# A change to a kernel

A Trainium2 kernel in raw Bass. Each change is traced through the code before it is run; then its result is given, and at the end why.

## The inputs

From the reference program:

~~~python
kernel_name = 'mk_gnn_preln_d2_gnn_r8_747c07'
~~~

The reference program's inputs, by name, type and shape:

~~~text
x: float32 [12500, 64]
src: int32 [200000]
dst: int32 [200000]
edge_attr_64: float32 [200000, 64]
L0_gnn_W_l: float32 [64, 256]
L0_gnn_b_l: float32 [256]
L0_gnn_W_r: float32 [64, 256]
L0_gnn_b_r: float32 [256]
L0_gnn_W_e: float32 [64, 256]
L0_gnn_att: float32 [4, 64]
L0_gnn_bias: float32 [64]
L0_gnn_gamma: float32 [64]
L0_gnn_beta: float32 [64]
L1_gnn_w_l: float32 [64, 64]
L1_gnn_w_r: float32 [64, 64]
L1_gnn_b: float32 [64]
~~~

## The kernel

This version passes the check below. Parts that the changes do not touch are left out, as marked.

~~~python
import numpy as np
N, E, F, H = 12500, 200000, 64, 4
NB = 98
# ... lines 4 to 10 stand in the diff
MC = H * WC
AC = 265
CH = NS * 128 // 32
BIGNEG = -1.0e30
# ... lines 15 to 21 stand in the diff
    def sb(name, shape, dt=f32):
        return nc.alloc_sbuf_tensor(name, shape, dt).ap()
    def dram(name, shape, dt=f32):
        return nc.dram_tensor(name, shape, dt, kind="Internal").ap()
# ... lines 26 to 35 stand in the diff
    Wb = sb("Wb", [1, 2, MC])
    a8 = sb("a8", [128, MC])
    REP = sb("REP", [128, 256 + 192])
    W2 = sb("W2", [128, F])
    Wl2 = sb("Wl2", [128, 2, F])
    Wb5 = sb("Wb5", [5, F])
    ones = sb("ones", [1, 128])
# ... lines 43 to 63 stand in the diff
    class Tick:
        def __init__(self, name):
            self.s, self.n = nc.alloc_semaphore(name), 0
        def on(self, ins, k=1):
            ins.then_inc(self.s, k)
            self.n += k
            return ins
# ... lines 71 to 78 stand in the diff
        nsem[0] += 1
        return Tick(f"d{nsem[0]}")
    def dma(eng, o, i, t):
        t.on(eng.dma_start(o, i), 16)
    def v(ins):
        sv.on(ins)
        sv.wait(V)
    def barrier():
        nc.all_engine_barrier()
    def bc(ap, shape):
        return ap.to_broadcast(shape)
    dW, dC, dX, dT = dsem(), dsem(), dsem(), dsem()
    X03, X3 = (t.rearrange("p (b f) -> p b f", f=F) for t in (X0, X))
    dma(S, X03, x.rearrange("(b p) f -> p b f", p=128), dX)
    dma(A, C, cst, dC)
# ... lines 94 to 96 left out
    def by_head(t, rows):
        return t[rows, :].rearrange("p (h c) -> p h c", c=WC)
    Wz4, Wr4 = by_head(Wz, slice(0, 128)), by_head(Wr, slice(0, 65))
    a84 = by_head(a8, slice(0, 128))
    Wb4 = Wb.rearrange("p t (h c) -> p t h c", c=WC)
    dma(S, REP, rep, dW)
    dma(S, Wz4[0:64, :, 0:F], w_l.rearrange("k (h f) -> k h f", f=F), dW)
    dma(S, Wz4[64:128, :, 0:F], w_e.rearrange("k (h f) -> k h f", f=F), dW)
    dma(S, Wr4[0:64, :, 0:F], w_r.rearrange("k (h f) -> k h f", f=F), dW)
    dma(S, Wb4[:, 0, :, 0:F], b_l.rearrange("(o h f) -> o h f", o=1, f=F), dW)
    dma(S, Wb4[:, 1, :, 0:F], b_r.rearrange("(o h f) -> o h f", o=1, f=F), dW)
    dma(S, W2[0:64, :], v_l, dW)
    dma(S, W2[64:128, :], v_r, dW)
    for h in range(H):
        dma(S, Wl2[(h % 2) * 64:(h % 2) * 64 + 64, h // 2, :], w_l[:, h * F:(h + 1) * F], dW)
    dma(S, Wb5[0:4, :], b_l.rearrange("(h f) -> h f", f=F), dW)
# ... lines 113 to 119 stand in the diff
    sg.on(Q.memset(pad, -5.0))
    dK = dsem()
    sg.wait(S)
    dma(S, keyD[:, 0:1], pad, dK)
    dma(S, keyD[:, NS * 128 + 1:NS * 128 + 2], pad, dK)
# ... lines 125 to 131 stand in the diff
    v(V.memset(prow[:, 0:1], 0.0))
    sv.wait(P)
    sg.wait(P)
    for c in range(4):
        w = min(512, NT - 512 * c)
        sp.on(P.matmul(PS[:, c, 0:w], ones, prow[:, 512 * c:512 * c + w], start=True, stop=True))
    sp.wait(A)
    for c in range(4):
        w = min(512, NT - 512 * c)
        sa.on(A.copy(TB[:, 512 * c:512 * c + w], PS[:, c, 0:w]))
    sa.wait(V)
    cnt, bst, b128, eoff, bcl = (sm[:, i, 0:13] for i in range(5))
    for k in range(13):
        v(V.tensor_scalar(CMP, TB[:, 0:NT], sidx[:, k:k + 1], None, ALU.is_le))
# ... lines 146 to 151 left out
    tI = sb("tI", [128, 3, 13], i32)
# ... lines 153 to 155 left out
    sv.wait(Q, S)
    dG, dB = dsem(), dsem()
    dI = AL[:, 0:NS].bitcast(i32).rearrange("p (k e) -> p k e", e=128)
    sI = AL[:, NS:2 * NS].bitcast(i32).rearrange("p (k e) -> p k e", e=128)
    for k in range(13):
        for o, t in ((dI, dst_t), (sI, src_t)):
            dG.on(Q.indirect_dma_start(o[:, k, :], None, t,
                                       bass.IndirectOffsetOnAxis(tI[:, 0, k:k + 1], 0)), 16)
    with nc.allow_non_contiguous_dma(reason="two small tables, once"):
        for r in range(2):
# ... lines 166 to 172 stand in the diff
    SF = BIG[:, NS:2 * NS]
    DF = BIG[:, 2 * NS:3 * NS].rearrange("p (k e) -> p k e", e=128)
    V1, V2 = BIG[:, 3 * NS:4 * NS], BIG[:, 4 * NS:5 * NS]
    v(V.tensor_copy(SF, AL[:, NS:2 * NS].bitcast(i32)))
    v(V.tensor_copy(BIG[:, 2 * NS:3 * NS], AL[:, 0:NS].bitcast(i32)))
    for k in range(13):
# ... lines 179 to 184 stand in the diff
    v(V.tensor_scalar(V2, V1, -1.0, None, ALU.add))
    sv.wait(S)
    dma(S, keyD[:, 1:1 + NS * 128].rearrange("o (k p e) -> (o p) k e", p=128, e=128),
        V2.rearrange("p (k e) -> p k e", e=128), dK)
    MR, MS = BIG[:, 5 * NS:6 * NS], BIG[:, 6 * NS:7 * NS].bitcast(i32)
    for which, frm, to in ((0, RELf, MR), (1, SF, MS)):
        for k in range(13):
            bk = which * 4 + k // 4
            sp.on(P.transpose(PS[:, bk, (k % 4) * 128:(k % 4) * 128 + 128], frm[:, k * 128:k * 128 + 128], ident))
        sp.wait(V)
        for q in range(4):
# ... lines 196 to 202 stand in the diff
    dK.wait(S)
# ... lines 204 to 210 stand in the diff
        v(V.tensor_reduce(lin[0:n], prod[0:n], AX.X, ALU.add))
        v(V.tensor_scalar(w4[:, :, 64], lin[0:n], 0.2, None, ALU.mult))
        v(V.tensor_scalar(w4[:, :, 65], lin[0:n], -0.2, None, ALU.mult))
    v(V.tensor_scalar(a84[:, :, 0:F], attv, 0.8, None, ALU.mult))
    v(V.tensor_tensor(Wb4[:, 0, :, 0:F], Wb4[:, 0, :, 0:F], Wb4[:, 1, :, 0:F], ALU.add))
# ... lines 216 to 218 left out
    v(V.tensor_copy(Wr[64:65, :], Wb[:, 0, :]))
    v(V.tensor_copy(Wzs, Wz))
    v(V.tensor_tensor(Wzs[0:64, :], Wzs[0:64, :], Wr[0:64, :], ALU.add))
    v(V.tensor_scalar(Wl2, Wl2, 0.25, None, ALU.mult))
    v(V.tensor_scalar(Wb5[0:4, :], Wb5[0:4, :], 0.25, None, ALU.mult))
    def layernorm_relu(xin, hout, scr, t0):
# ... lines 225 to 239 left out
        v(V.tensor_tensor(hout, hout, bc(rstd.unsqueeze(2), [128, NB, F]), ALU.mult))
    dX.wait(V)
    H0 = AL[:, 0:NB * F]
    H03 = H0.rearrange("p (b f) -> p b f", f=F)
    layernorm_relu(X03, H03, SCR, 8)
    sv.wait(S, P)
    dH = dsem()
    dma(S, hD.rearrange("(b p) f -> p b f", p=128), H03, dH)
    barrier()
# ... lines 249 to 378 stand in the diff
    dD = dsem()
    kf = keyD[0, :]
    for h in range(4):
        rows = bass.AP(kf.tensor, 0, [[CH, 32], [1, CH + 2]])
        dma(S, D[h:128:4, :], rows, dD)
    AL4 = AL.rearrange("p (j c h) -> p c j h", c=52, h=4)
    dE.wait(V)
    v(V.tensor_copy(LM.rearrange("p (c j h) -> p c j h", j=32, h=4), AL4))
    sv.wait(P)
    def move(q, o, i):
        if q % 2:
            sa.on(A.copy(o, i))
# ... lines 391 to 409 left out
    row = zall.rearrange("p s a f -> p (s a f)")
# ... lines 411 to 453 left out
    LM4 = LM.rearrange("p (j c h) -> p c j h", c=52, h=4)
    for q in range(26):
# ... lines 456 to 461 left out
        for r in range(4):
            c = 4 * k + r
            sp.on(P.transpose(PS[:, q % 4, r * 128:r * 128 + 128], frm[:, c * 128:c * 128 + 128], ident))
        sp.wait(A if q % 2 else V)
# ... lines 466 to 541 stand in the diff
    ACC = BIG[:, 0:NB * AC].rearrange("p (b c) -> p b c", c=AC)
    es3 = LM[:, 0:NB * F].rearrange("p (b f) -> p b f", f=F)
    den, Mx, ct = ACC[:, :, 256:260], ACC[:, :, 260:264], ACC[:, :, 264]
    SM = sm
    rc, ac1 = SM[:, 0, :], SM[:, 1, :]
    def sm4(k):
        return SM[:, k:k + 4, :].rearrange("p k b -> p (k b)").rearrange("p (b h) -> p b h", h=4)
    as4, w4 = sm4(2), sm4(6)
    v(V.tensor_scalar(rc, ct, 1.0, None, ALU.max))
    v(V.reciprocal(rc, rc))
    v(V.tensor_scalar(ac1, ct, 1.0, -1.0, ALU.min, ALU.add))
# ... lines 553 to 596 stand in the diff
    v(V.tensor_tensor(as4, as4, w4, ALU.subtract))
    sv.wait(A)
    sa.on(A.activation(Mx, Mx, ACT.Exp))
    sa.on(A.activation(as4, as4, ACT.Exp))
    sa.wait(V)
    v(V.tensor_tensor(den, den, Mx, ALU.mult))
    v(V.tensor_tensor(den, den, as4, ALU.add))
    v(V.tensor_scalar(w4, den, 1e-16, None, ALU.add))
    v(V.reciprocal(w4, w4))
# ... lines 606 to 668 stand in the diff
    YC, SQ = BIG[:, 0:NB * F], BIG[:, NB * F:2 * NB * F]
    YC3, SQ3 = (t.rearrange("p (b f) -> p b f", f=F) for t in (YC, SQ))
    gam, bet, b1 = REP[:, 256:320], REP[:, 320:384], REP[:, 384:448]
    part, mu, sc = rb[:, 0, 0:F], rb[:, 1, 0:F], rb[:, 2, 0:F]
    def total(t3, to, scale):
        v(V.tensor_reduce(part, t3.rearrange("p b f -> p f b"), AX.X, ALU.add))
# ... lines 675 to 677 left out
        v(V.tensor_scalar(to, PS[:, 0, 0:F], scale, None, ALU.mult))
    def whole(ap):
        return bc(ap.unsqueeze(1), [128, NB, F])
    v(V.tensor_scalar(Y3[:, NB - 1, :], Y3[:, NB - 1, :], padm, None, ALU.mult))
    total(Y3, mu, 1.0 / N)
# ... lines 683 to 693 left out
    v(V.tensor_tensor(sc, sc, gam, ALU.mult))
    v(V.tensor_tensor(YC3, YC3, whole(sc), ALU.mult))
    v(V.tensor_tensor(YC3, YC3, whole(bet), ALU.add))
    v(V.tensor_scalar(YC, YC, 0.0, None, ALU.max))
    dX.wait(V)
    v(V.tensor_tensor(X, X, YC, ALU.add))
    Z2 = BIG[:, 2 * NB * F:4 * NB * F].rearrange("p (b c) -> p b c", c=128)
    layernorm_relu(X3, YC3, SQ, 8)
    dH2 = dsem()
    sv.wait(S)
    dma(S, h2D.rearrange("(b p) f -> p b f", p=128), YC3, dH2)
    v(V.memset(Z2[:, :, 0:F], 0.0))
    v(V.tensor_copy(Z2[:, :, F:128], YC3))
    dH2.wait(S, Q)
# ... lines 708 to 781 stand in the diff
    from concourse import mybir
    from concourse.bass_utils import run_bass_kernel_spmd
    a = {k: np.asarray(t) for k, t in inputs.items()}
    src, dst = a["src"], a["dst"]
    more = NT * 128 - E
    arrays = {
        "x": np.concatenate([a["x"], np.zeros((NP - N, F), np.float32)]),
        "src_t": np.concatenate([src, np.zeros(more, np.int32)]).reshape(NT, 128),
        "dst_t": np.concatenate([dst, np.full(more, -(1 << 20), np.int32)]).reshape(NT, 128),
        "dfirst": np.ascontiguousarray(dst[::128]).reshape(1, NT),
        "ea": np.concatenate([a["edge_attr_64"], np.zeros((more, F), np.float32)]),
        "w_l": a["L0_gnn_W_l"], "b_l": a["L0_gnn_b_l"], "w_r": a["L0_gnn_W_r"], "b_r": a["L0_gnn_b_r"],
        "w_e": a["L0_gnn_W_e"],
        "rep": np.tile(np.concatenate([a["L0_gnn_att"].reshape(-1), a["L0_gnn_gamma"], a["L0_gnn_beta"],
                                       a["L1_gnn_b"]])[None, :], (128, 1)),
        "bias": a["L0_gnn_bias"],
        "v_l": np.ascontiguousarray(a["L1_gnn_w_l"].T), "v_r": np.ascontiguousarray(a["L1_gnn_w_r"].T),
# ... lines 799 to 805 stand in the diff
    aps = [nc.dram_tensor(k, t.shape, mybir.dt.from_np(t.dtype), kind="ExternalInput").ap() for k, t in arrays.items()]
    out = nc.dram_tensor("out", (NP, F), mybir.dt.float32, kind="ExternalOutput").ap()
    build(nc, *aps, out)
    r = run_bass_kernel_spmd(nc, [arrays], core_ids=[0])
    return r.results[0]["out"][:N]
~~~

## The check

Each version is built for the chip and then run in the instruction-level simulator with its race detector on. The run must end, and the outputs must be finite and agree with the reference within bounds. A version can fail by a data race, a semaphore race, a deadlock, NaN or inf, wrong values, a read of memory that it has not written, or a refusal by the build. The simulator fills memory that was never written with NaN and refuses most reads of bytes that still belong to an earlier tile. The race detector takes semaphore waits and drains, with what follows from them, as order. Queue order serves between TensorE's matmuls and transposes, except in the row-tile case below; on another engine it does not order a compute instruction's write after an earlier compute instruction's read, whatever the distance. It also counts as data races, when nothing orders them, two engines on one PSUM bank and 32-partition quadrant, reads included; two matmuls from different row tiles of one tiling mode into one bank and quadrant; and two Pool instructions in which different Q7 cores both read or both write the same 16 partitions, the cores being counted from each operand's start partition. A wait on an engine's compute instruction covers its earlier compute instructions. Most reads of SBUF or PSUM bytes last written under another tensor's name are refused, padding included.

## Change 1, to the kernel above

~~~diff
--- before.py
+++ after.py
@@ -4,7 +4,7 @@
 NP = NB * 128
 NT = 1563
 NS = 1664
-G = 32
+G = 128
 NIT = NS // G
 NHALF = NS // 16
 WC = 66
@@ -15,7 +15,7 @@
 def build(nc, x, src_t, dst_t, dfirst, ea, w_l, b_l, w_r, b_r, w_e, rep, bias, v_l, v_r, cst, trow, out):
     import concourse.bass as bass
     from concourse import mybir
-    f32, i32 = mybir.dt.float32, mybir.dt.int32
+    f32, bf16, i32 = mybir.dt.float32, mybir.dt.bfloat16, mybir.dt.int32
     ALU, ACT, AX = mybir.AluOpType, mybir.ActivationFunctionType, mybir.AxisListType
     ds = bass.ds
     V, A, P, Q, S = nc.vector, nc.scalar, nc.tensor, nc.gpsimd, nc.sync
@@ -26,10 +26,11 @@
     BIG = sb("BIG", [128, 98 * AC + 16])
     AL = sb("AL", [128, NS * 4])
     LM = sb("LM", [128, NS * 4])
-    X0, SCR = BIG[:, 12000:12000 + NB * F], BIG[:, 18300:18300 + NB * F]
+    X0, SCR = BIG[:, 13000:13000 + NB * F], BIG[:, 19300:19300 + NB * F]
     X = AL[:, 0:NB * F]
-    C = sb("C", [128, 128 + 128 + 13 + 1])
+    C = sb("C", [128, 128 + 128 + 13 + 2])
     ident, iota, sidx, padm = C[:, 0:128], C[:, 128:256], C[:, 256:269], C[:, 269:270]
+    pidx = C[:, 270:271]
     Wz = sb("Wz", [128, MC])
     Wzs = sb("Wzs", [128, MC])
     Wr = sb("Wr", [65, MC])
@@ -43,21 +44,23 @@
     allone = sb("allone", [128, 128])
     zall = sb("zall", [128, 16, 2, F])
     zo = sb("zo", [128, 2, 256])
-    tmp = sb("tmp", [128, 2, MC])
-    oh = sb("oh", [128, 3, 128])
+    tmp = sb("tmp", [128, MC])
+    oh = sb("oh", [128, 2, 4, 128])
+    ohT = sb("ohT", [128, 2, 4, 128])
     mS = sb("mS", [128, 2, 16], i32)
     mR = sb("mR", [128, 2, 16])
+    alq = sb("alq", [128, 2, 64])
     bT = sb("bT", [1, NS], i32)
-    eT = sb("eT", [1, NS], i32)
     sm = sb("sm", [128, 16, NB])
     rb = sb("rb", [128, 8, AC])
-    exst = sb("exst", [128, 2, 64])
+    rB = rb.rearrange("p s c -> p (s c)")[:, 0:2048].bitcast(bf16).rearrange("p (h s e) -> p h s e", h=2, e=128)
     PS = nc.alloc_psum_tensor("PS", [128, 8, 512], f32).ap()
     hD = dram("hD", [NP, F])
     h2D = dram("h2D", [NP, F])
     keyD = dram("keyD", [1, NS * 128 + 2])
     metaS = dram("metaS", [NHALF, 128, 16], i32)
     metaR = dram("metaR", [NHALF, 128, 16])
+    relD = dram("relD", [NHALF, 16 * 128], bf16)
     tabD = dram("tabD", [2, NS], i32)
     hsD = dram("hsD", [NS // 4, 128, 4 * F])
     eaD = dram("eaD", [128, NB * F])
@@ -71,8 +74,23 @@
         def wait(self, *engines):
             for e in engines:
                 e.wait_ge(self.s, self.n)
-    def take(eng, sem, k=1):
-        eng.wait_ge(sem, k).then_inc(sem, -k)
+    class Flow:
+        def __init__(self, name):
+            self.s, self.n, self.eng = nc.alloc_semaphore(name), 0, None
+        def take(self, eng, k=1):
+            assert self.eng in (None, eng)
+            self.eng = eng
+            self.n += k
+            eng.wait_ge(self.s, self.n)
+        def close(self):
+            if self.n:
+                self.eng.wait_ge(self.s, self.n).then_inc(self.s, -self.n)
+            self.n, self.eng = 0, None
+    def take1(eng, sem):
+        eng.wait_ge(sem, 1).then_inc(sem, -1)
+    def close(*flows):
+        for f in flows:
+            f.close()
     sv, sa, sp, sg = Tick("sv"), Tick("sa"), Tick("sp"), Tick("sg")
     nsem = [0]
     def dsem():
@@ -113,7 +131,6 @@
     dma(S, Wb5[4:5, :], bias.rearrange("(o f) -> o f", o=1), dW)
     sg.on(Q.memset(ones, 1.0))
     sg.on(Q.memset(allone, 1.0))
-    sg.on(Q.memset(rb[:, :, 264:265], 1.0))
     sg.on(Q.memset(a84[:, :, 64:65], 1.0))
     sg.on(Q.memset(a84[:, :, 65:66], -1.0))
     pad = zall[0:1, 0, 0, 0:1]
@@ -125,7 +142,7 @@
     TB, CMP = BIG[:, 0:2048], BIG[:, 2048:2048 + NT]
     dT.wait(V)
     dC.wait(V, P)
-    prow, fbi = LM[0:1, 1600:1600 + NT], eT[0:1, 0:NT]
+    prow, fbi = LM[0:1, 1600:1600 + NT], LM[0:1, 3200:3200 + NT].bitcast(i32)
     v(V.tensor_scalar(fbi, bT[0:1, 0:NT], 7, None, ALU.arith_shift_right))
     v(V.tensor_copy(prow, fbi))
     v(V.tensor_tensor(prow, prow, TR, ALU.add))
@@ -166,7 +183,6 @@
             dma(S, tabD[r, :].rearrange("(k p) -> p k", p=128), tI[:, 1 + r, :], dB)
     dB.wait(S)
     dma(S, bT, tabD[0:1, :], dB)
-    dma(S, eT, tabD[1:2, :], dB)
     dB.wait(S, V, P)
     dG.wait(V)
     REL = BIG[:, 0:NS].rearrange("p (k e) -> p k e", e=128)
@@ -179,6 +195,11 @@
         sv.on(V.tensor_scalar(REL[:, k, :], DF[:, k, :], b128[:, k:k + 1], None, ALU.subtract))
     sv.wait(V, P)
     RELf, DFf = BIG[:, 0:NS], BIG[:, 2 * NS:3 * NS]
+    RB = BIG[:, 7 * NS:7 * NS + NS // 2].bitcast(bf16)
+    v(V.tensor_copy(RB, RELf))
+    sv.wait(S)
+    dM = dsem()
+    dma(S, relD.rearrange("(k a) (b e) -> (a b) k e", a=8, e=128), RB.rearrange("p (k e) -> p k e", e=128), dM)
     v(V.tensor_scalar(V1, RELf, 0.0, None, ALU.is_ge))
     v(V.scalar_tensor_tensor(V2, RELf, 127.0, V1, ALU.is_le, ALU.mult))
     v(V.scalar_tensor_tensor(V1, DFf, 1.0, V2, ALU.add, ALU.mult))
@@ -196,7 +217,6 @@
             w = min(512, NS - 512 * q)
             sv.on(V.tensor_copy(to[:, 512 * q:512 * q + w], PS[:, which * 4 + q, 0:w]))
     sv.wait(S)
-    dM = dsem()
     dma(S, metaR.rearrange("a p c -> p a c"), MR.rearrange("p (a c) -> p a c", c=16), dM)
     dma(S, metaS.rearrange("a p c -> p a c"), MS.rearrange("p (a c) -> p a c", c=16), dM)
     dM.wait(S)
@@ -204,7 +224,7 @@
     dW.wait(V, P)
     sg.wait(V)
     lin = sm[:, 5, 0:4]
-    prod = tmp[:, 0, 0:256].rearrange("p (h f) -> p h f", f=F)
+    prod = tmp[:, 0:256].rearrange("p (h f) -> p h f", f=F)
     attv = REP[:, 0:256].rearrange("p (h f) -> p h f", f=F)
     def extend(w4, n):
         v(V.tensor_tensor(prod[0:n], w4[:, :, 0:F], attv[0:n], ALU.mult))
@@ -249,130 +269,168 @@
     hT = zo.rearrange("p t c -> p (t c)")[0:65, :].rearrange("p (t c) -> p t c", c=128)
     sv.on(V.memset(hT[64:65, :, :], 1.0))
     sv.wait(P)
-    xr_t, xr_c, xr_m, xr_o = [], [], [], []
-    for b in range(NB):
-        if b >= 2:
-            P.wait_ge(sa.s, xr_c[b - 2])
-        sp.on(P.transpose(PS[0:64, b % 2, 0:128], H03[:, b, :], ident))
-        xr_t.append(sp.n)
-        A.wait_ge(sp.s, sp.n)
-        if b >= 4:
-            A.wait_ge(sp.s, xr_m[b - 4])
-        sa.on(A.copy(hT[0:64, b % 4, :], PS[0:64, b % 2, 0:128]))
-        xr_c.append(sa.n)
-        P.wait_ge(sa.s, sa.n)
-        if b >= 2:
-            P.wait_ge(sv.s, xr_o[b - 2])
-        sp.on(P.matmul(PS[:, 2 + b % 2, 0:MC], hT[:, b % 4, :], Wr, start=True, stop=True))
-        xr_m.append(sp.n)
-        V.wait_ge(sp.s, sp.n)
-        sv.on(V.tensor_copy(BIG[:, b * MC:(b + 1) * MC], PS[:, 2 + b % 2, 0:MC]))
-        xr_o.append(sv.n)
+    at = {}
+    for b in range(NB + 1):
+        if b < NB:
+            if b >= 2:
+                P.wait_ge(sa.s, at["copy", b - 2])
+            sp.on(P.transpose(PS[0:64, b % 2, 0:128], H03[:, b, :], ident))
+            if b >= 4:
+                A.wait_ge(sp.s, at["mul", b - 4])
+            sp.wait(A)
+            sa.on(A.copy(hT[0:64, b % 4, :], PS[0:64, b % 2, 0:128]))
+            at["copy", b] = sa.n
+        if b >= 1:
+            b -= 1
+            P.wait_ge(sa.s, at["copy", b])
+            if b >= 4:
+                P.wait_ge(sv.s, at["out", b - 4])
+            sp.on(P.matmul(PS[:, 2 + b % 4, 0:MC], hT[:, b % 4, :], Wr, start=True, stop=True))
+            at["mul", b] = sp.n
+            sp.wait(V)
+            sv.on(V.tensor_copy(BIG[:, b * MC:(b + 1) * MC], PS[:, 2 + b % 4, 0:MC]))
+            at["out", b] = sv.n
     v(V.memset(LM, 0.0))
     dH.wait(S, Q)
     barrier()
     def sems(name, n):
         return [nc.alloc_semaphore(f"{name}{i}") for i in range(n)]
-    hs, es, st, ms, mr, mf = sems("hs", 8), sems("es", 16), sems("st", 4), sems("ms", 2), sems("mr", 2), sems("mf", 2)
-    ef, t_rdy, zo_rdy, oh_rdy, ea_rdy, m_rdy, dv_done, c_stt, c_acc, go = sems("p1_", 10)
+    def flows(name, n):
+        return [Flow(f"{name}{i}") for i in range(n)]
+    NQ = G // 4
+    hs = sems("hs", 8)
     assert [q.num for q in hs] == list(range(hs[0].num, hs[0].num + 8))
+    es, st, ms, mr, mb, mf = flows("es", 4), flows("st", 4), flows("ms", 2), flows("mr", 2), flows("mb", 2), flows("mf", 2)
+    ef, t_rdy, zo_rdy, oh_rdy, ea_rdy, m_rdy, dv_done, c_acc, go, fin = flows("p1_", 10)
     Q.inc_swdge_sem(hs, [64] * 8, mode="add")
     for q in st:
-        S.sem_inc(q, 16)
+        S.sem_inc(q.s, 16)
     for q in mf:
-        S.sem_inc(q, 1)
-    S.sem_inc(ef, 16)
-    S.sem_inc(dv_done, 2)
-    S.sem_inc(c_acc, 1)
-    barrier()
-    def load_meta(i, half, src=True):
-        take(S, mf[half])
-        row = ds(i * 2 + half, 1)
-        S.dma_start(mR[:, half, :], metaR[row, :, :].rearrange("a p c -> (a p) c")).then_inc(mr[half], 16)
+        S.sem_inc(q.s, 1)
+    S.sem_inc(ef.s, 4)
+    S.sem_inc(dv_done.s, 3)
+    S.sem_inc(c_acc.s, 1)
+    barrier()
+    def load_meta(i, half, src=True, turned=True):
+        p = half % 2
+        mf[p].take(S)
+        row = ds(i * (G // 16) + half, 1)
+        S.dma_start(mR[:, p, :], metaR[row, :, :].rearrange("a p c -> (a p) c")).then_inc(mr[p].s, 16)
         if src:
-            S.dma_start(mS[:, half, :], metaS[row, :, :].rearrange("a p c -> (a p) c")).then_inc(ms[half], 16)
-    def table(eng, tab, i, name, top):
-        regs = [eng.alloc_register(f"{name}{j}") for j in range(G)]
-        for q in range(0, G, 16):
-            eng.load(regs[q:q + 16], tab[0:1, ds(i * G + q, 16)])
-        return regs, top
-    def value(eng, t, j):
-        return eng.snap(t[0][j], donate=True, min_val=0, max_val=t[1])
-    def onehot(j, sem):
-        half = j // 16
-        if j % 16 == 0:
-            take(V, mr[half], 16)
-        V.tensor_scalar(oh[:, j % 3, :], iota, mR[:, half, j % 16:j % 16 + 1], None, ALU.is_equal).then_inc(sem, 1)
-    LM3 = LM
+            S.dma_start(mS[:, p, :], metaS[row, :, :].rearrange("a p c -> (a p) c")).then_inc(ms[p].s, 16)
+        if turned:
+            S.dma_start(rB[:, p, :, :].rearrange("p s e -> p (s e)"),
+                        relD[row, :].rearrange("a c -> (a c)").partition_broadcast(128)).then_inc(mb[p].s, 16)
+    class Table:
+        def __init__(self, eng, tab, i, name, top):
+            self.eng, self.tab, self.i, self.top = eng, tab, i, top
+            self.regs = [eng.alloc_register(f"{name}{j}") for j in range(16)]
+        def __call__(self, j):
+            if j % 16 == 0:
+                self.eng.load(self.regs, self.tab[0:1, ds(self.i * G + j, 16)])
+            return self.eng.snap(self.regs[j % 16], min_val=0, max_val=self.top)
+    def onehots(q):
+        p = (q // 4) % 2
+        if q % 4 == 0:
+            mr[p].take(V, 16)
+        k = q % 4
+        return V.tensor_tensor(oh[:, q % 2, :, :], bc(iota.unsqueeze(1), [128, 4, 128]),
+                               bc(mR[:, p, 4 * k:4 * k + 4].unsqueeze(2), [128, 4, 128]), ALU.is_equal)
+    def onehots_turned(q):
+        p = (q // 4) % 2
+        if q % 4 == 0:
+            mb[p].take(V, 16)
+        k = q % 4
+        return V.tensor_scalar(ohT[:, q % 2, :, :], rB[:, p, 4 * k:4 * k + 4, :], pidx, None, ALU.is_equal)
     with nc.Fori(0, NIT) as i:
-        et = table(S, eT, i, "e", NT * 128 - 128)
+        et = Table(S, tabD[1:2, :], i, "e", NT * 128 - 128)
         for j in range(G):
-            if j in (0, 8):
-                load_meta(i, j // 8)
-            take(S, ef)
-            S.dma_start(zall[:, j % 16, 1, :], ea[ds(value(S, et, j), 128), :]).then_inc(es[j % 16], 16)
+            if j == 0:
+                load_meta(i, 0)
+            if j % 16 == 8 and j + 8 < G:
+                load_meta(i, j // 16 + 1)
+            if j % 4 == 0:
+                ef.take(S)
+            S.dma_start(zall[:, j % 16, 1, :], ea[ds(et(j), 128), :]).then_inc(es[(j // 4) % 4].s, 16)
         for j in range(G):
+            q = j // 4
             if j % 16 == 0:
-                Q.inc_swdge_sem(hs[j // 4:j // 4 + 4], [64] * 4, mode="sub")
-                Q.sem_inc(go, 1)
-                take(Q, ms[j // 16], 16)
+                Q.inc_swdge_sem(hs[q % 8:q % 8 + 4], [64] * 4, mode="sub")
+                Q.sem_inc(go.s, 1)
+                ms[(j // 16) % 2].take(Q, 16)
             if j % 4 == 0:
-                take(Q, st[(j % 16) // 4], 16)
+                st[q % 4].take(Q, 16)
             Q.indirect_dma_start(zall[:, j % 16, 0, :], None, hD,
-                                 bass.IndirectOffsetOnAxis(mS[:, j // 16, j % 16:j % 16 + 1], 0)
-                                 ).then_inc(hs[j // 4], 16)
-        pt = table(P, bT, i, "pb", NB - 1)
-        def turn(j):
-            if j % 16 == 0:
-                take(P, go)
+                                 bass.IndirectOffsetOnAxis(mS[:, (j // 16) % 2, j % 16:j % 16 + 1], 0)
+                                 ).then_inc(hs[q % 8], 16)
+        pt = Table(P, bT, i, "pb", NB - 1)
+        def turn(p):
+            for j in (2 * p, 2 * p + 1):
+                if j % 16 == 0:
+                    take1(P, go.s)
+                if j % 4 == 0:
+                    P.wait_ge(hs[(j // 4) % 8], 64)
+                    es[(j // 4) % 4].take(P, 64)
+                ins = P.transpose(PS[:, p % 2, (j % 2) * 128:(j % 2) * 128 + 128],
+                                  zall[:, j % 16, :, :].rearrange("p t f -> p (t f)"), ident)
+            ins.then_inc(t_rdy.s, 1)
+        def products(j):
+            o = oh[:, (j // 4) % 2, j % 4, :]
             if j % 4 == 0:
-                P.wait_ge(hs[j // 4], 64)
-            take(P, es[j % 16], 16)
-            ins = P.transpose(PS[:, j % 2, 0:128], zall[:, j % 16, :, :].rearrange("p t f -> p (t f)"), ident)
-            take(P, oh_rdy)
-            P.transpose(PS[:, j % 2, 128:256], oh[:, j % 3, :], ident).then_inc(t_rdy, 1)
-        def products(j):
-            take(P, dv_done)
-            P.matmul(PS[:, 4 + j % 2, 0:F], oh[:, j % 3, :], zall[:, j % 16, 1, :],
-                     start=True, stop=True).then_inc(ea_rdy, 1)
-            take(P, zo_rdy)
-            k = P.matmul(PS[:, 2 + j % 2, 0:MC], zo[:, j % 2, 0:128], Wz, start=True, stop=False)
-            k.then_inc(ef, 1)
-            P.matmul(PS[:, 2 + j % 2, 0:MC], zo[:, j % 2, 128:256], BIG[:, ds(value(P, pt, j) * MC, MC)],
-                     start=False, stop=True).then_inc(m_rdy, 1)
+                oh_rdy.take(P)
+            dv_done.take(P)
+            P.matmul(PS[:, 5 + j % 3, 0:F], o, zall[:, j % 16, 1, :], start=True, stop=True).then_inc(ea_rdy.s, 1)
+            if j % 2 == 0:
+                zo_rdy.take(P)
+            k = P.matmul(PS[:, 2 + j % 3, 0:MC], zo[:, (j // 2) % 2, (j % 2) * 128:(j % 2) * 128 + 128], Wz,
+                         start=True, stop=False)
+            if j % 4 == 3:
+                k.then_inc(ef.s, 1)
+            P.matmul(PS[:, 2 + j % 3, 0:MC], ohT[:, (j // 4) % 2, j % 4, :], BIG[:, ds(pt(j) * MC, MC)],
+                     start=False, stop=True).then_inc(m_rdy.s, 1)
+        turn(0)
+        for p in range(G // 2):
+            if p + 1 < G // 2:
+                turn(p + 1)
+            products(2 * p)
+            products(2 * p + 1)
+        for p in range(G // 2):
+            t_rdy.take(A)
+            A.copy(zo[:, p % 2, :], PS[:, p % 2, 0:256]).then_inc(zo_rdy.s, 1)
+            if p % 2 == 1:
+                q = p // 2
+                A.dma_start(hsD[ds(i * NQ + q, 1), :, :].rearrange("a p (s f) -> (a p) s f", f=F),
+                            zall[:, 4 * (q % 4):4 * (q % 4) + 4, 0, :]).then_inc(st[q % 4].s, 16)
+        vt = Table(V, bT, i, "vb", NB - 1)
+        def keep_alpha(half):
+            V.tensor_copy(AL[:, ds(i * (4 * G) + 64 * half, 64)], alq[:, half % 2, :])
+        onehots(0)
+        onehots_turned(0).then_inc(oh_rdy.s, 1)
+        for j in range(G):
+            ea_rdy.take(V)
+            c_acc.take(V)
+            if j % 16 == 1 and j > 16:
+                keep_alpha(j // 16 - 1)
+            a = LM[:, ds(vt(j) * F, F)]
+            V.tensor_tensor(a, a, PS[:, 5 + j % 3, 0:F], ALU.add).then_inc(c_acc.s, 1)
+            if j % 4 == 1 and j // 4 + 1 < NQ:
+                onehots(j // 4 + 1)
+                onehots_turned(j // 4 + 1).then_inc(oh_rdy.s, 1)
+            m_rdy.take(V)
+            for h in range(H):
+                m = PS[:, 2 + j % 3, h * WC:(h + 1) * WC]
+                k = V.scalar_tensor_tensor(m, m, 0.0, a84[:, h, :], ALU.max, ALU.mult,
+                                           accum_out=alq[:, (j // 16) % 2, 4 * (j % 16) + h:4 * (j % 16) + h + 1])
+            k.then_inc(dv_done.s, 1)
             if j % 16 == 15:
-                P.sem_inc(mf[j // 16], 1)
-        turn(0)
-        for j in range(G):
-            if j + 1 < G:
-                turn(j + 1)
-            products(j)
-        for j in range(G):
-            take(A, t_rdy)
-            A.copy(zo[:, j % 2, :], PS[:, j % 2, 0:256]).then_inc(zo_rdy, 1)
-            if j % 4 == 3:
-                q = (j % 16) // 4
-                A.dma_start(hsD[ds(i * (G // 4) + j // 4, 1), :, :].rearrange("a p (s f) -> (a p) s f", f=F),
-                            zall[:, 4 * q:4 * q + 4, 0, :]).then_inc(st[q], 16)
-        vt = table(V, bT, i, "vb", NB - 1)
-        for j in range(3):
-            onehot(j, oh_rdy)
-        for j in range(G):
-            take(V, ea_rdy)
-            take(V, c_acc)
-            a = LM3[:, ds(value(V, vt, j) * F, F)]
-            V.tensor_tensor(a, a, PS[:, 4 + j % 2, 0:F], ALU.add).then_inc(c_acc, 1)
-            take(V, m_rdy)
-            V.scalar_tensor_tensor(tmp[:, j % 2, :], PS[:, 2 + j % 2, 0:MC], 0.0, a8,
-                                   ALU.max, ALU.mult).then_inc(c_stt, 1)
-            if j + 3 < G:
-                onehot(j + 3, oh_rdy)
-            take(V, c_stt)
-            V.tensor_reduce(AL[:, ds(i * (4 * G) + 4 * j, 4)],
-                            tmp[:, j % 2, :].rearrange("p (h c) -> p h c", c=WC), AX.X, ALU.add).then_inc(dv_done, 1)
+                V.sem_inc(mf[(j // 16) % 2].s, 1)
+        V.drain().then_inc(fin.s, 1)
+        fin.take(V)
+        keep_alpha(G // 16 - 1)
+        close(*es, *st, *ms, *mr, *mb, *mf, ef, t_rdy, zo_rdy, oh_rdy, ea_rdy, m_rdy, dv_done, c_acc, go, fin)
     barrier()
     for q in st:
-        S.wait_ge(q, 16)
+        S.wait_ge(q.s, 16)
     dE = dsem()
     dma(S, eaD, LM[:, 0:NB * F], dE)
     D, Fl, AT = BIG[:, 0:CH + 2], BIG[:, 6660:6660 + CH + 1], BIG[:, 13320:13320 + CH]
@@ -466,76 +524,65 @@
         move(q, to[:, 4 * k:4 * k + 4, :, :], PS[:, q % 4, :].rearrange("p (c j h) -> p c j h", c=4, h=4))
         marks.append((sv.n, sa.n))
     barrier()
+    sg.on(Q.memset(rb[:, :, 264:265], 1.0))
+    sg.wait(P)
     v(V.memset(BIG[:, 0:NB * AC], 0.0))
     hb = zall.rearrange("p s a f -> p (s a f)").rearrange("p (q s f) -> p q s f", s=4, f=F)
-    hqa, hqd = sems("hqa", 4), sems("hqd", 4)
-    o2_rdy, x_rdy, ag_rdy, rbf, hbf, c2_acc, x_st = sems("p2_", 7)
-    S.sem_inc(hbf, 4)
-    S.sem_inc(rbf, 8)
-    S.sem_inc(c2_acc, 1)
+    hq = flows("hq", 4)
+    o2_rdy, hx, x_rdy, px_rdy, ag_rdy, rbf, hbf, c2_acc, lm_st = flows("p2_", 9)
+    S.sem_inc(hbf.s, 2)
+    S.sem_inc(rbf.s, 2)
+    S.sem_inc(c2_acc.s, 1)
     barrier()
     with nc.Fori(0, NIT) as i:
-        for j in range(0, G, 4):
-            if j in (0, 8):
-                load_meta(i, j // 8, False)
-            take(S, hbf)
-            q = (j // 4) % 4
-            r = hsD[ds(i * (G // 4) + j // 4, 1), :, :].rearrange("a p c -> (a p) c")
-            S.dma_start(hb[:, q, 0:3, :].rearrange("p s f -> p (s f)"), r[:, 0:3 * F]).then_inc(hqa[q], 16)
-            S.dma_start(hb[:, q, 3, :], r[:, 3 * F:4 * F]).then_inc(hqd[q], 16)
+        for q in range(NQ):
+            if q == 0:
+                load_meta(i, 0, False, False)
+            if q % 4 == 2 and q + 2 < NQ:
+                load_meta(i, q // 4 + 1, False, False)
+            hbf.take(S)
+            S.dma_start(hb[:, q % 4, :, :].rearrange("p s f -> p (s f)"),
+                        hsD[ds(i * NQ + q, 1), :, :].rearrange("a p c -> (a p) c")).then_inc(hq[q % 4].s, 16)
+        for q in range(NQ):
+            rbf.take(A)
+            A.sem_inc(hbf.s, 1)
+            hq[q % 4].take(A, 16)
+            r = rb[:, 4 * (q % 2):4 * (q % 2) + 4, :]
+            A.copy(r[:, :, 256:260], AL[:, ds(i * (4 * G) + 16 * q, 16)].rearrange("p (s h) -> p s h", h=4)
+                   ).then_inc(hx.s, 1)
+            A.copy(r[:, :, 260:264], LM[:, ds(i * (4 * G) + 16 * q, 16)].rearrange("p (s h) -> p s h", h=4)
+                   ).then_inc(lm_st.s, 1)
+            lm_st.take(A)
+            for k in range(4):
+                ins = A.activation(r[:, k, 192:256], hb[:, q % 4, k, :], ACT.Copy, scale=r[:, k, 259:260])
+            ins.then_inc(x_rdy.s, 1)
+        for q in range(NQ):
+            hx.take(Q)
+            r = rb[:, 4 * (q % 2):4 * (q % 2) + 4, :]
+            Q.tensor_tensor(r[:, :, 0:192].rearrange("p s (h f) -> p s h f", f=F),
+                            bc(hb[:, q % 4, :, :].unsqueeze(2), [128, 4, 3, F]),
+                            bc(r[:, :, 256:259].unsqueeze(3), [128, 4, 3, F]), ALU.mult).then_inc(px_rdy.s, 1)
         for j in range(G):
-            q = (j // 4) % 4
-            if j % 16 == 0:
-                A.copy(exst[:, j // 16, :], AL[:, ds(i * (4 * G) + 4 * j, 64)]).then_inc(x_st, 1)
-                take(A, x_st)
             if j % 4 == 0:
-                take(A, rbf, 4)
-                if j >= 8:
-                    A.sem_inc(hbf, 1)
-                r0 = j % 8
-                A.copy(rb[:, r0:r0 + 4, 256:260],
-                       AL[:, ds(i * (4 * G) + 4 * j, 16)].rearrange("p (s h) -> p s h", h=4))
-                A.copy(rb[:, r0:r0 + 4, 260:264],
-                       LM[:, ds(i * (4 * G) + 4 * j, 16)].rearrange("p (s h) -> p s h", h=4))
-                take(A, hqa[q], 16)
-            if j % 4 != 3:
-                for h in range(H):
-                    k = A.activation(rb[:, j % 8, h * F:(h + 1) * F], hb[:, q, j % 4, :], ACT.Copy,
-                                     scale=exst[:, j // 16, (j % 16) * 4 + h:(j % 16) * 4 + h + 1])
-                k.then_inc(x_rdy, 1)
-        A.sem_inc(hbf, 0 + 0) if False else None
+                o2_rdy.take(P)
+                x_rdy.take(P)
+                px_rdy.take(P)
+            P.matmul(PS[:, j % 8, 0:AC], oh[:, (j // 4) % 2, j % 4, :], rb[:, j % 8, :],
+                     start=True, stop=True).then_inc(ag_rdy.s, 1)
+        vt = Table(V, bT, i, "wb", NB - 1)
+        onehots(0).then_inc(o2_rdy.s, 1)
         for j in range(G):
-            take(P, o2_rdy)
-            if j % 4 != 3:
-                take(P, x_rdy)
-            P.matmul(PS[:, j % 3, 0:AC], oh[:, j % 3, :], rb[:, j % 8, :], start=True, stop=True).then_inc(ag_rdy, 1)
-        vt = table(V, bT, i, "wb", NB - 1)
-        def own(j):
-            q = (j // 4) % 4
-            take(V, hqd[q], 16)
-            V.tensor_tensor(rb[:, j % 8, 0:256].rearrange("p (h f) -> p h f", f=F),
-                            bc(hb[:, q, 3, :].unsqueeze(1), [128, 4, F]),
-                            bc(AL[:, ds(i * (4 * G) + 4 * j, 4)].unsqueeze(2), [128, 4, F]), ALU.mult)
-        for j in range(3):
-            onehot(j, o2_rdy)
-        own(3)
-        for j in range(G):
-            take(V, ag_rdy)
-            take(V, c2_acc)
-            a = BIG[:, ds(value(V, vt, j) * AC, AC)]
-            V.tensor_tensor(a, a, PS[:, j % 3, 0:AC], ALU.add).then_inc(c2_acc, 1)
+            if j % 4 == 0 and j // 4 + 1 < NQ:
+                onehots(j // 4 + 1).then_inc(o2_rdy.s, 1)
+            ag_rdy.take(V)
+            c2_acc.take(V)
+            a = BIG[:, ds(vt(j) * AC, AC)]
+            V.tensor_tensor(a, a, PS[:, j % 8, 0:AC], ALU.add).then_inc(c2_acc.s, 1)
             if j % 4 == 3:
-                V.sem_inc(rbf, 4)
+                V.sem_inc(rbf.s, 1)
             if j % 16 == 15:
-                V.sem_inc(mf[j // 16], 1)
-            if j % 4 == 1 and j + 6 < G and j > 0:
-                own(j + 6) if False else None
-            if j % 4 == 0 and j + 7 < G:
-                own(j + 7)
-            if j + 3 < G:
-                onehot(j + 3, o2_rdy)
-        S.sem_inc(hbf, 0) if False else None
-        A.sem_inc(hbf, 2)
+                V.sem_inc(mf[(j // 16) % 2].s, 1)
+        close(*hq, *mr, *mf, o2_rdy, hx, x_rdy, px_rdy, ag_rdy, rbf, hbf, c2_acc, lm_st)
     barrier()
     dS = dsem()
     dma(S, LM[:, 0:NB * F], eaD, dS)
@@ -553,44 +600,55 @@
     v(V.tensor_scalar(ac1, ac1, -BIGNEG, None, ALU.mult))
     v(V.tensor_tensor(Mx, Mx, bc(ac1.unsqueeze(2), [128, NB, 4]), ALU.add))
     GB = 7
+    NG = NB // GB
     zg = AL[:, 0:2 * GB * 128].rearrange("p (t g c) -> p t g c", t=2, c=128)
     hDv = hD.rearrange("(b p) f -> p b f", p=128)
     dZ = [dsem(), dsem()]
     dS.wait(V)
-    seen = {}
-    grp_done = []
-    for g in range(NB // GB):
-        t = g % 2
+    z4 = zo.rearrange("p t (u c) -> p (t u) c", c=128)
+    at = {}
+    def self_loop_inputs(g):
+        t, bs = g % 2, slice(g * GB, (g + 1) * GB)
         if g >= 2:
-            S.wait_ge(sp.s, grp_done[g - 2])
-            V.wait_ge(sp.s, grp_done[g - 2])
-        dma(S, zg[:, t, :, 0:F], hDv[:, g * GB:(g + 1) * GB, :], dZ[t])
-        sv.on(V.tensor_tensor(zg[:, t, :, F:128], es3[:, g * GB:(g + 1) * GB, :],
-                              bc(rc[:, g * GB:(g + 1) * GB].unsqueeze(2), [128, GB, F]), ALU.mult))
-        sv.wait(P)
-        dZ[t].wait(P)
-        for u in range(GB):
-            b = g * GB + u
+            S.wait_ge(sp.s, at["turn", (g - 1) * GB - 1])
+            V.wait_ge(sp.s, at["turn", (g - 1) * GB - 1])
+        dma(S, zg[:, t, :, 0:F], hDv[:, bs, :], dZ[t])
+        sv.on(V.tensor_tensor(zg[:, t, :, F:128], es3[:, bs, :], bc(rc[:, bs].unsqueeze(2), [128, GB, F]), ALU.mult))
+        at["in", g] = sv.n, dZ[t].n
+    self_loop_inputs(0)
+    for b in range(NB + 1):
+        if b < NB:
+            g, u = b // GB, b % GB
+            if u == 0:
+                if g + 1 < NG:
+                    self_loop_inputs(g + 1)
+                P.wait_ge(sv.s, at["in", g][0])
+                P.wait_ge(dZ[g % 2].s, at["in", g][1])
             if b >= 2:
-                P.wait_ge(sa.s, seen["c", b - 2])
-            sp.on(P.transpose(PS[:, b % 2, 0:128], zg[:, t, u, :], ident))
+                P.wait_ge(sa.s, at["copy", b - 2])
+            sp.on(P.transpose(PS[:, b % 2, 0:128], zg[:, g % 2, u, :], ident))
+            at["turn", b] = sp.n
+            if b >= 4:
+                A.wait_ge(sp.s, at["mul", b - 4])
             sp.wait(A)
-            if b >= 2:
-                A.wait_ge(sp.s, seen["m", b - 2])
-            sa.on(A.copy(zo[:, b % 2, 0:128], PS[:, b % 2, 0:128]))
-            seen["c", b] = sa.n
-            sa.wait(P)
-            if b >= 2:
-                P.wait_ge(sv.s, seen["r", b - 2])
-            P.matmul(PS[:, 2 + b % 2, 0:MC], zo[:, b % 2, 0:128], Wzs, start=True, stop=False)
-            sp.on(P.matmul(PS[:, 2 + b % 2, 0:MC], ones, Wb[:, 0, :], start=False, stop=True))
-            seen["m", b] = sp.n
+            sa.on(A.copy(z4[:, b % 4, :], PS[:, b % 2, 0:128]))
+            at["copy", b] = sa.n
+        if b >= 1:
+            b -= 1
+            m = PS[:, 2 + b % 6, 0:MC]
+            if b >= 6:
+                P.wait_ge(sv.s, at["sum", b - 6])
+            P.matmul(m, ones, Wb[:, 0, :], start=True, stop=False)
+            P.wait_ge(sa.s, at["copy", b])
+            sp.on(P.matmul(m, z4[:, b % 4, :], Wzs, start=False, stop=True))
+            at["mul", b] = sp.n
             sp.wait(V)
-            v(V.scalar_tensor_tensor(tmp[:, b % 2, :], PS[:, 2 + b % 2, 0:MC], 0.0, a8, ALU.max, ALU.mult))
-            sv.on(V.tensor_reduce(as4[:, b, :], tmp[:, b % 2, :].rearrange("p (h c) -> p h c", c=WC),
-                                  AX.X, ALU.add))
-            seen["r", b] = sv.n
-        grp_done.append(sp.n)
+            for h in range(H):
+                w = slice(h * WC, (h + 1) * WC)
+                k = V.scalar_tensor_tensor(m[:, w], m[:, w], 0.0, a84[:, h, :], ALU.max, ALU.mult,
+                                           accum_out=as4[:, b, h:h + 1])
+            sv.on(k)
+            at["sum", b] = sv.n
     sv.wait(V)
     v(V.tensor_tensor(w4, Mx, as4, ALU.max))
     v(V.tensor_tensor(Mx, Mx, w4, ALU.subtract))
@@ -606,63 +664,67 @@
     v(V.tensor_tensor(Mx, Mx, w4, ALU.mult))
     v(V.tensor_tensor(as4, as4, w4, ALU.mult))
     v(V.tensor_tensor(den, den, w4, ALU.mult))
-    v(V.memset(ACC[:, :, 260], 1.0)) if False else None
     ow = sm4(10)
     v(V.tensor_copy(ow, Mx))
     v(V.memset(ACC[:, :, 260:261], 1.0))
-    Y = AL[:, 2 * GB * 128:2 * GB * 128 + 0]
     Y = LM[:, 0:NB * F]
     Y3 = Y.rearrange("p (b f) -> p b f", f=F)
-    hw = rb.rearrange("p s c -> p (s c)")[:, 0:1792].rearrange("p (g h f) -> p g h f", h=4, f=F)
-    aT = zo
-    a5 = tmp[0:5, :, 0:128]
-    seen = {}
-    grp_done = []
-    for g in range(NB // GB):
+    hw = rb.rearrange("p s c -> p (s c)")[:, 0:2048].rearrange("p (g h f) -> p g h f", h=4, f=F)
+    a5 = tmp[0:5, 0:256].rearrange("p (t c) -> p t c", c=128)
+    sv.wait(P, Q, S)
+    at = {}
+    def own_inputs(g):
         t = g % 2
-        bs = slice(g * GB, (g + 1) * GB)
         if g >= 2:
-            S.wait_ge(sv.s, grp_done[g - 2])
-        else:
-            sv.wait(S)
-        dma(S, zg[:, t, :, 0:F], hDv[:, bs, :], dZ[t])
-        dZ[t].wait(V)
-        sv.wait(V)
-        acc4 = ACC[:, bs, 0:256].rearrange("p b (h f) -> p b h f", f=F)
-        full = [128, GB, 4, F]
-        for u in range(GB):
-            b = g * GB + u
-            sv.on(V.tensor_tensor(acc4[:, u], acc4[:, u], bc(ow[:, b, :].unsqueeze(2), [128, 4, F]), ALU.mult))
-            sv.on(V.tensor_tensor(hw[:, u], bc(zg[:, t, u, 0:F].unsqueeze(1), [128, 4, F]),
+            S.wait_ge(sg.s, at["own", (g - 1) * GB - 1])
+        dma(S, zg[:, t, :, 0:F], hDv[:, g * GB:(g + 1) * GB, :], dZ[t])
+        at["in", g] = dZ[t].n
+    own_inputs(0)
+    for b in range(NB + 1):
+        if b < NB:
+            g, u = b // GB, b % GB
+            if u == 0:
+                if g + 1 < NG:
+                    own_inputs(g + 1)
+                Q.wait_ge(dZ[g % 2].s, at["in", g])
+            if b >= 8:
+                Q.wait_ge(sv.s, at["agg", b - 8])
+            sg.on(Q.tensor_tensor(hw[:, b % 8], bc(zg[:, g % 2, u, 0:F].unsqueeze(1), [128, 4, F]),
                                   bc(as4[:, b, :].unsqueeze(2), [128, 4, F]), ALU.mult))
-        sv.wait(V)
-        sv.on(V.tensor_tensor(ACC[:, bs, 0:256], ACC[:, bs, 0:256], hw.rearrange("p g h f -> p g (h f)"), ALU.add))
-        grp_done.append(sv.n)
-        sv.wait(P)
-        for u in range(GB):
-            b = g * GB + u
+            at["own", b] = sg.n
+            sg.wait(V)
+            for h in range(H):
+                a = ACC[:, b, h * F:(h + 1) * F]
+                k = V.scalar_tensor_tensor(a, a, ow[:, b, h:h + 1], hw[:, b % 8, h], ALU.mult, ALU.add)
+            sv.on(k)
+            at["agg", b] = sv.n
             k = b % 2
             if b >= 2:
-                P.wait_ge(sa.s, seen["c", b - 2])
+                P.wait_ge(sa.s, at["copy", b - 2])
+            P.wait_ge(sv.s, at["agg", b])
             P.transpose(PS[:, k, 0:128], ACC[:, b, 0:128], ident)
             P.transpose(PS[:, k, 128:256], ACC[:, b, 128:256], ident)
             sp.on(P.transpose(PS[0:5, k, 256:384], ACC[:, b, 256:261], ident))
+            if b >= 2:
+                A.wait_ge(sp.s, at["mul", b - 2])
             sp.wait(A)
-            if b >= 2:
-                A.wait_ge(sp.s, seen["m", b - 2])
-            sa.on(A.copy(aT[:, k, :], PS[:, k, 0:256]))
+            A.copy(zo[:, k, :], PS[:, k, 0:256])
             sa.on(A.copy(a5[:, k, :], PS[0:5, k, 256:384]))
-            seen["c", b] = sa.n
-            sa.wait(P)
-            if b >= 2:
-                P.wait_ge(sv.s if False else sa.s, seen["y", b - 2])
-            P.matmul(PS[:, 2 + k, 0:F], aT[:, k, 0:128], Wl2[:, 0, :], start=True, stop=False)
-            P.matmul(PS[:, 2 + k, 0:F], aT[:, k, 128:256], Wl2[:, 1, :], start=False, stop=False)
-            sp.on(P.matmul(PS[:, 2 + k, 0:F], a5[:, k, :], Wb5, start=False, stop=True))
-            seen["m", b] = sp.n
-            sp.wait(A)
-            sa.on(A.copy(Y3[:, b, :], PS[:, 2 + k, 0:F]))
-            seen["y", b] = sa.n
+            at["copy", b] = sa.n
+        if b >= 1:
+            b -= 1
+            k, y = b % 2, PS[:, 2 + b % 6, 0:F]
+            P.wait_ge(sa.s, at["copy", b])
+            if b >= 6:
+                P.wait_ge(sv.s, at["out", b - 6])
+            P.matmul(y, zo[:, k, 0:128], Wl2[:, 0, :], start=True, stop=False)
+            P.matmul(y, zo[:, k, 128:256], Wl2[:, 1, :], start=False, stop=False)
+            sp.on(P.matmul(y, a5[:, k, :], Wb5, start=False, stop=True))
+            at["mul", b] = sp.n
+            sp.wait(V)
+            sv.on(V.tensor_copy(Y3[:, b, :], y))
+            at["out", b] = sv.n
+    sv.wait(V)
     sa.wait(V)
     barrier()
     dma(S, X3, x.rearrange("(b p) f -> p b f", p=128), dX)
@@ -708,74 +770,77 @@
     g1 = sems("g1", 8)
     assert [q.num for q in g1] == list(range(g1[0].num, g1[0].num + 8))
     Q.inc_swdge_sem(g1, [64] * 8, mode="add")
-    gf, o3_rdy, a3_rdy, c3_acc, go3 = sems("p3_", 5)
-    S.sem_inc(gf, 16)
-    S.sem_inc(c3_acc, 1)
+    gf, o3_rdy, a3_rdy, c3_acc, go3 = flows("p3_", 5)
+    S.sem_inc(gf.s, 4)
+    S.sem_inc(c3_acc.s, 1)
     barrier()
     Zf = BIG[:, 2 * NB * F:4 * NB * F]
     with nc.Fori(0, NIT) as i:
-        load_meta(i, 0)
-        load_meta(i, 1)
+        for half in range(G // 16):
+            load_meta(i, half, True, False)
+        for j in range(G):
+            q = j // 4
+            if j % 16 == 0:
+                Q.inc_swdge_sem(g1[q % 8:q % 8 + 4], [64] * 4, mode="sub")
+                Q.sem_inc(go3.s, 1)
+                ms[(j // 16) % 2].take(Q, 16)
+            if j % 4 == 0:
+                gf.take(Q)
+            Q.indirect_dma_start(zall[:, j % 16, 0, :], None, h2D,
+                                 bass.IndirectOffsetOnAxis(mS[:, (j // 16) % 2, j % 16:j % 16 + 1], 0)
+                                 ).then_inc(g1[q % 8], 16)
         for j in range(G):
             if j % 16 == 0:
-                Q.inc_swdge_sem(g1[j // 4:j // 4 + 4], [64] * 4, mode="sub")
-                Q.sem_inc(go3, 1)
-                take(Q, ms[j // 16], 16)
+                take1(P, go3.s)
             if j % 4 == 0:
-                take(Q, gf, 4)
-            Q.indirect_dma_start(zall[:, j % 16, 0, :], None, h2D,
-                                 bass.IndirectOffsetOnAxis(mS[:, j // 16, j % 16:j % 16 + 1], 0)
-                                 ).then_inc(g1[j // 4], 16)
+                o3_rdy.take(P)
+                P.wait_ge(g1[(j // 4) % 8], 64)
+            P.matmul(PS[:, j % 8, 0:F], oh[:, (j // 4) % 2, j % 4, :], zall[:, j % 16, 0, :],
+                     start=True, stop=True).then_inc(a3_rdy.s, 1)
+        vt = Table(V, bT, i, "ub", NB - 1)
+        onehots(0).then_inc(o3_rdy.s, 1)
         for j in range(G):
-            take(P, o3_rdy)
-            if j % 16 == 0:
-                take(P, go3)
-            if j % 4 == 0:
-                P.wait_ge(g1[j // 4], 64)
-            P.matmul(PS[:, j % 3, 0:F], oh[:, j % 3, :], zall[:, j % 16, 0, :],
-                     start=True, stop=True).then_inc(a3_rdy, 1)
-        vt = table(V, bT, i, "ub", NB - 1)
-        for j in range(3):
-            onehot(j, o3_rdy)
-        for j in range(G):
-            take(V, a3_rdy)
-            take(V, c3_acc)
-            a = Zf[:, ds(value(V, vt, j) * 128, F)]
-            V.tensor_tensor(a, a, PS[:, j % 3, 0:F], ALU.add).then_inc(c3_acc, 1)
+            if j % 4 == 0 and j // 4 + 1 < NQ:
+                onehots(j // 4 + 1).then_inc(o3_rdy.s, 1)
+            a3_rdy.take(V)
+            c3_acc.take(V)
+            a = Zf[:, ds(vt(j) * 128, F)]
+            V.tensor_tensor(a, a, PS[:, j % 8, 0:F], ALU.add).then_inc(c3_acc.s, 1)
             if j % 4 == 3:
-                V.sem_inc(gf, 4)
+                V.sem_inc(gf.s, 1)
             if j % 16 == 15:
-                V.sem_inc(mf[j // 16], 1)
-            if j + 3 < G:
-                onehot(j + 3, o3_rdy)
+                V.sem_inc(mf[(j // 16) % 2].s, 1)
+        close(*ms, *mr, *mf, gf, o3_rdy, a3_rdy, c3_acc, go3)
     barrier()
     v(V.tensor_tensor(Z2[:, :, 0:F], Z2[:, :, 0:F], bc(rc.unsqueeze(2), [128, NB, F]), ALU.mult))
     v(V.tensor_tensor(X3, X3, whole(b1), ALU.add))
     sv.wait(P)
-    seen = {}
+    at = {}
     dO = dsem()
     outv = out.rearrange("(b p) f -> p b f", p=128)
-    for b in range(NB):
-        k = b % 2
-        if b >= 2:
-            P.wait_ge(sa.s, seen["c", b - 2])
-        sp.on(P.transpose(PS[:, k, 0:128], Z2[:, b, :], ident))
-        sp.wait(A)
-        if b >= 2:
-            A.wait_ge(sp.s, seen["m", b - 2])
-        sa.on(A.copy(zo[:, k, 0:128], PS[:, k, 0:128]))
-        seen["c", b] = sa.n
-        sa.wait(P)
-        if b >= 2:
-            P.wait_ge(sv.s, seen["y", b - 2])
-        sp.on(P.matmul(PS[:, 2 + k, 0:F], zo[:, k, 0:128], W2, start=True, stop=True))
-        seen["m", b] = sp.n
-        sp.wait(V)
-        sv.on(V.tensor_tensor(X3[:, b, :], X3[:, b, :], PS[:, 2 + k, 0:F], ALU.add))
-        seen["y", b] = sv.n
-        if b % 14 == 13:
-            sv.wait(S)
-            dma(S, outv[:, b - 13:b + 1, :], X3[:, b - 13:b + 1, :], dO)
+    for b in range(NB + 1):
+        if b < NB:
+            if b >= 2:
+                P.wait_ge(sa.s, at["copy", b - 2])
+            sp.on(P.transpose(PS[:, b % 2, 0:128], Z2[:, b, :], ident))
+            if b >= 4:
+                A.wait_ge(sp.s, at["mul", b - 4])
+            sp.wait(A)
+            sa.on(A.copy(z4[:, b % 4, :], PS[:, b % 2, 0:128]))
+            at["copy", b] = sa.n
+        if b >= 1:
+            b -= 1
+            P.wait_ge(sa.s, at["copy", b])
+            if b >= 6:
+                P.wait_ge(sv.s, at["out", b - 6])
+            sp.on(P.matmul(PS[:, 2 + b % 6, 0:F], z4[:, b % 4, :], W2, start=True, stop=True))
+            at["mul", b] = sp.n
+            sp.wait(V)
+            sv.on(V.tensor_tensor(X3[:, b, :], X3[:, b, :], PS[:, 2 + b % 6, 0:F], ALU.add))
+            at["out", b] = sv.n
+            if b % 14 == 13:
+                sv.wait(S)
+                dma(S, outv[:, b - 13:b + 1, :], X3[:, b - 13:b + 1, :], dO)
     dO.wait(S)
 def kernel(**inputs):
     import concourse.bacc as bacc
@@ -799,7 +864,7 @@
     }
     p = np.arange(128)
     arrays["cst"] = np.concatenate([np.eye(128), np.tile(p[None, :], (128, 1)), p[:, None] + 128 * np.arange(13)[None, :],
-                                    (p < N - (NB - 1) * 128)[:, None]], axis=1).astype(np.float32)
+                                    (p < N - (NB - 1) * 128)[:, None], p[:, None]], axis=1).astype(np.float32)
     arrays["trow"] = np.arange(NT, dtype=np.float32).reshape(1, NT)
     arrays = {k: np.ascontiguousarray(t) for k, t in arrays.items()}
     nc = bacc.Bacc("TRN2", target_bir_lowering=False, num_devices=1)
~~~

### Trace

1. Hunks in order.
- `G` becomes 128, so `NIT` is 13. `bf16` is added. `X0, SCR` move to BIG 13000 and 19300. `C` grows to 271 columns with `pidx`. `tmp` shrinks, `oh` becomes [128,2,4,128], `ohT`, `alq` and `relD` are new, `eT` and `exst` go, and `rB` is a bf16 view of `rb`.
- `Flow` counts cumulatively and `close` subtracts once per trip.
- The early memset of `rb[:, :, 264:265]` moves after phase 1, and `fbi` moves into LM.
- `RB` is written, sent to `relD`, and counted on `dM`.
- The xr loop is pipelined over banks 0-1 and 2-5.
- Phase 1 uses banks 0-1, 2-4 and 5-7; phases 2 and 3 use all eight banks.
- The self-loop, aggregate and output loops are pipelined over banks 0-1 and 2-7.
- `cst` gains a column.

2. Space and views. Growth is `oh` +2560, `ohT` +4096, `alq` +512, C +4; shrinkage is `eT` 6656, `tmp` 1056, `exst` 512. The net is 1052 B less per partition, so space closes. `rB` needs 2·16·128 bf16 = 2048 fp32 words and `rb` has 2120. `cst` has 128+128+13+1+1 = 271 columns, which matches C. SCR ends at 25572 of 25986.

3. Does `RB` hit live bytes? It covers BIG 11648 to 12480; MS ends at 11648 and X0 now begins at 13000. Its DMA is on `dM`, and `dM.wait(S)` plus the later `barrier()` come before xr overwrites BIG. In `relD`, partition 16a+b and column block k go to row 8k+a, piece b, which is slot 128k+p. bf16 is exact for integers up to 256, and larger ones cannot round into 0..127, so equality with `pidx` keeps its meaning.

4. Phase 1 PE and ScalarE. `turn(p+1)` writes bank (p+1)%2. Was pair p-1 copied out? `products(2p-2)` executed `zo_rdy.take(P)` for pair p-1 before it. `A.copy(zo[:, p%2, :]...)` waits `t_rdy` of `turn(p)`, which P issues after the products of pair p-2, the last readers of that slot. The Trainium skill (TensorE page) states that MATMULs complete in program order, so the transpose's increment covers those reads.

5. Banks 2-4 and 5-7. `dv_done` starts at 3; `products(j)` wants j+1, hence V increments for 0..j-3. At j=3 that is V's j=0, which used banks 5 and 2, the ones about to be rewritten. At j=127 it is j=124. Closed by `k.then_inc(dv_done.s, 1)`.

6. One-hots. At V j=4q+1 the slot (q+1)%2 is rewritten, last read by quad q-1. V has taken `ea_rdy` for 4q+1, which follows all of quad q-1 on P, `ohT` reads included. At j=0 of a new trip, V has already taken `m_rdy` for 127.

7. `alq`. `keep_alpha` at j=17 reads what j=15 accumulated. Does a wait cover j=15? `ea_rdy` of 17 implies `dv_done` 18, only V's 0..14, so that alone leaves a hole. But `c_acc.take(V)` precedes it with value 18, the add of j=16, issued after j=15's instructions, and a wait covers earlier ones. The rewrite of the slot at j=32 comes after `c_acc` waits that cover the copy. The last half has `V.drain().then_inc(fin.s, 1)` and `fin.take(V)`. The instruction itself has one PSUM tensor input and writes fp32 to PSUM in place, which is legal.

8. Loads. `ef` starts at 4; S at quad q wants q+1, so q-3 quads are finished and quad q-4's slot is free. `st[q%4]` guards the gathers: quad 4 wants 32, being the initial 16 plus quad 0's store. `hs[0:4]` is subtracted again at j=32. Has P passed its waits on quads 0-3? Q at j=28 took `st[3]` at 32, so quad 3's store landed after P's `t_rdy`. `go` then stops P from seeing the stale 64.

9. Meta slots. Block 2 is loaded at S j=24 and needs `mf[0]` at 2, from V j=15. V j=15 needs `turn(8)`, whose edges S issued at j=16..19, so no cycle. V's sequencer increment does not prove V's datapath finished, but `ea_rdy` of j=12 already required `oh_rdy` of that block's last one-hot. Q's reads of `mS` are covered by P's `hs` waits.

10. `close`. For `mf`, init 1 plus 4 increments per trip less 4 leaves 1. At S's close three V increments suffice, and the next take of 1 waits for the fourth. For `es[0]`, 8·64 = 512 is subtracted by P, the sole waiter. S may add for the next trip first, but P's take of 512 already passed, so this wait cannot be met early by the new increments. `go` has n = 0, so its close does nothing. After the loop `st` returns to 16 only with the last store.

11. Phase 2. S for quad s needs s-1 increments of `hbf`, which means A's `rbf.take` at quad s-2, which means V finished quad s-4: the slot is free. Q's product waits `hx`, from an A copy issued after `hq`, so the `hb` load is ordered for Q. A's scale read of column 259 follows `lm_st.take(A)`. Q writes 0:192, A writes 192:264, the ones sit at 264; the memset is before a barrier. All Pool operands start at partition 0 with three free dims.

12. Bank j%8 in phase 2. Quad q on P needs adds 4q-8..4q-5. `o2_rdy` for q comes from `onehots(q)`, issued at V j=4(q-1) after add 4q-5. It closes exactly. Phase 3 has the same shape with `o3_rdy`. Its `g1` subtraction at j=32 follows `gf.take(Q)` at j=28, value 8, so V is past quad 3.

13. Later loops. Group g's self-loop input waits `at["turn", (g-1)*GB-1]`, the last turn of group g-2. `z4` has four slots with `at["mul", b-4]`, and banks 2-7 wait b-6. In the aggregate loop `hw` has eight slots with `at["agg", b-8]`, and `own_inputs` waits `sg` at the last product of g-2. The first S load follows `sv.wait(P, Q, S)`, which implies that P read all of `zg`. `a5` and `zo` wait `at["mul", b-2]`.

14. Register tables. S now loads from `tabD[1:2, :]`, written by the `dB` transfers and waited with `dB.wait(S)`. Sixteen registers are reloaded every 16 slots and snapped before use. The Trainium skill does not say whether a register load from DRAM is restricted.

15. Weighing. No printed line gives an unordered pair or a missing count. The riskiest new access is `keep_alpha` reading `alq`, closed by `c_acc.take(V)`. What remains is builder acceptance of DRAM register loads and the large close decrements beside next-trip DMA increments. The forecast is a pass.

Verdict before the run: it passes the check (chance of passing: 75 in 100).

### Result

The version passed the check.

## Why change 1 passed

A near version failed with a data race:

~~~text
RaceCondition: Single-core race (core 0)
WRITE(tmp) without proper synchronization with prior op WRITE(tmp) which is DVE instruction #197, but this WRITE is only synchronized with DVE instructions through #196.
Prior Instruction I-5232 : DVE TensorScalarPtr wait:S[p1_5]>=1 out=[dt.float32@tmp_set:[[264, 128], [1, 66]], dt.float32@alq_set:[[128, 128], [1, 1]]] in=[dt.float32@PS_set+1024:[[4096, 128], [1, 66]], 0, dt.float32@a8_set:[[264, 128], [1, 66]]] op0=AluOpType.max reverse0=False op1=AluOpType.mult reverse1=False apply_transpose=False is_tensor_scalar_addr=False is_scalar_tensor_tensor=True is_tensor_tensor_scan=False negate_second_output=False 
[cut]
~~~

From that version to this one:

~~~diff
--- before.py
+++ after.py
@@ -419,6 +419,6 @@
             m_rdy.take(V)
             for h in range(H):
-                k = V.scalar_tensor_tensor(tmp[:, h * WC:(h + 1) * WC], PS[:, 2 + j % 3, h * WC:(h + 1) * WC], 0.0,
-                                           a84[:, h, :], ALU.max, ALU.mult,
+                m = PS[:, 2 + j % 3, h * WC:(h + 1) * WC]
+                k = V.scalar_tensor_tensor(m, m, 0.0, a84[:, h, :], ALU.max, ALU.mult,
                                            accum_out=alq[:, (j // 16) % 2, 4 * (j % 16) + h:4 * (j % 16) + h + 1])
             k.then_inc(dv_done.s, 1)
~~~

The easiest place to break is the group of four `V.scalar_tensor_tensor` calls for each `j` in phase 1. Only their `accum_out` is wanted, but each must also write a full 66-column output.

The near version sent that output to `tmp[:, h * WC:(h + 1) * WC]`, the same bytes at every `j`. The message's prior write, I-5232, reads PS+1024 (bank 2) and writes `tmp` from column 0. That is h=0 of a slot in bank 2, and its wait for 1 on p1_5, which is `m_rdy`, makes it j=0. The second instruction is cut; it is the same head at j=1, because from j=2 on `c_acc.take(V)` waits for the add of j=1, issued after the j=0 calls. By then `c_acc.take(V)` has waited only for the add of j=0, which stands just before that call. This fits order through #196 but not #197. Waits for the matmuls of j=1 do not cover V's j=0 calls, because `dv_done` starts at 3.

Here `m = PS[:, 2 + j % 3, h * WC:(h + 1) * WC]` is both input and output, so j=1 writes bank 3. Bank 2 returns at j=3. There P's `dv_done.take(P)` wants 4, which needs V's increment for j=0, and V then takes `m_rdy`.

The rule comes from the stated check and the message: queue order does not serve between Vector writes. The old kernel alternated `tmp[:, j % 2, :]` and waited with `take(V, c_stt)`.

The trace in hindsight. Step 5 decided it: its count, V's increments for 0..j-3 before P rewrites the banks, is what orders the in-place outputs, and it recounts correctly (j=3 needs V's j=0). Step 7 called the in-place write legal but did not ask why the discarded output no longer goes to `tmp`; the write-after-write hazard between successive `j` went unnamed, though step 5 quotes the increment that orders each reuse of a bank. Its `alq` count holds: `c_acc` at 18 needs the adds of j=0..16.

The pass settles, for this build and simulator, step 14's doubt about register loads from `tabD` and step 15's about the `close` decrements. What a chip does with either is not run.

To carry over. When a Vector instruction is kept only for its `accum_out`, check where its full output goes: a scratch range rewritten on each trip needs a wait or an explicit drain between the writes, while an output rotated through buffers needs a counted wait or such a drain before each reuse.
